# A change to a kernel

A Trainium2 kernel in raw Bass. Each change is traced through the code before it is run; then its result is given, and at the end why.

## The inputs

From the reference program:

~~~python
kernel_name = 'mk_flamingo_gated_d1_seqx_r4_4e5f4d'
~~~

The reference program's inputs, by name, type and shape:

~~~text
x: float32 [8, 256, 512]
ctx_2048: float32 [8, 256, 512]
mask_BxS2_bk0: bool [8, 256]
g_xattn: float32 [1]
g_ffn: float32 [1]
L0_ffn_w_router: float32 [8, 512]
L0_ffn_w_gate: float32 [8, 192, 512]
L0_ffn_w_up: float32 [8, 192, 512]
L0_ffn_w_down: float32 [8, 512, 192]
~~~

## The kernel

This version passes the check below. Parts that the changes do not touch are left out, as marked.

~~~python
import concourse.bass as bass
from concourse import mybir
from concourse.alu_op_type import AluOpType as ALU
from contextlib import ExitStack, nullcontext
B, S, D = 8, 256, 512
T = B * S
E, I = 8, 192
NTK = 16
NT = 39
NTP = 40
NF = 2 * T // 128
KC = 4
DW = 520
NB = 7
ROWS = T + 128 * NB
NU = 5 * E
NST = 8
SPLIT = [0, 1, 2] + [2] * 5 + [3, 2, 3, 2, 3, 2, 2]
EV = 2
VS = [(7, 4), (6, 4), (7, 0), (7, 1), (7, 2), (7, 3), (6, 0), (6, 1), (6, 2), (6, 3)]
NV = 5
VA = 3
NA = NU - 2 * NV
EB = 4
NE = 4 * EB - 7
NEP = (NE + 3) // 4 * 4
NL = 32
NXT = 7
EPS = 1e-5
DB = 6
GATHERS = [[6, 7, 8], [], [], [9], [10, 11], [12, 13]] + [[j + 8] for j in range(6, NT - 8)] + [[]] * 8
SIDES = [(2, 2, 5), (2, 2, 3), (1, 1, 2), (1, 1, 2), (2, 2, 2), (2, 2, 3), (1, 3, 4), (2, 1, 4)] + [(0, 0, 0)] * 31
AHEAD = 12
SCALE = float(D) ** -0.5
def flamingo(nc, x, ctxn, ctxt, mask, gates, wr, wgu, wd1, wd2, cst, cstb, out):
    fp32 = mybir.dt.float32
    f32r = mybir.dt.float32r
    bf16 = mybir.dt.bfloat16
    fp16 = mybir.dt.float16
    i32 = mybir.dt.int32
    u32 = mybir.dt.uint32
    ACT = mybir.ActivationFunctionType
    AX = mybir.AxisListType
    x2s = nc.dram_tensor("x2s", [T, DW], fp32, kind="Internal").ap()
    ctx = ExitStack()
    with ctx:
        def sb(name, shape, dt=fp32, where=None):
            return (where or ctx).enter_context(nc.sbuf_tensor(name, shape, dt))
        def pb(name):
            return ctx.enter_context(nc.psum_tensor(name, [128, 512], fp32))
        def sem(name):
            return ctx.enter_context(nc.semaphore(name))
        WGh = sb("WGh", [128, E, KC, 2 * I], f32r)
        WGl = sb("WGl", [128, E, KC, 2 * I], f32r)
        WD1h = sb("WD1h", [128, E, D], f32r)
        WD1l = sb("WD1l", [128, E, D], f32r)
        WD2 = sb("WD2", [128, E, D], f32r)
        WGhf = WGh[:].rearrange("p e k c -> p (e k c)")
        WGlf = WGl[:].rearrange("p e k c -> p (e k c)")
        CS = sb("CS", [128, 525])
        ident = CS[:, 0:128]
        io128 = CS[:, 128:256]
        tv = CS[:, 256:272]
        io8 = CS[:, 272:304].rearrange("p (i k e) -> p i k e", i=2, k=2)
        lte = CS[:, 320:336].rearrange("p (a e) -> p a e", a=2)
        lq = CS[:, 336:337]
        eq = CS[:, 337:338]
        rcol = CS[:, 338:339]
        eps2 = CS[:, 340:341]
        mhalf = CS[:, 341:342]
        io40 = CS[:, 342:382]
        padr = CS[:, 446:486]
        bit = CS[:, 486:516]
        euler = CS[:, 516:517]
        ones64 = CS[:, 382:446]
        CB = sb("CB", [128, 272], bf16)
        tri = CB[:, 0:128]
        onesb = CB[:, 128:256]
        idb = CB[:, 256:264]
        ebr = CB[:, 264:272]
        WR = sb("WR", [128, KC, E])
        rs1 = sb("rs1", [128, 16])
        rs2 = sb("rs2", [128, 16])
        nb1 = sb("nb1", [128, 16])
        nb2 = sb("nb2", [128, 16])
        mv1 = sb("mv1", [128, 16, 2])
        mv2 = sb("mv2", [128, 16, 2])
        st = sb("st", [128, 2, 6])
        nmx = sb("nmx", [128, 16])
        rsum = sb("rsum", [128, 16])
        rinv = sb("rinv", [128, 16])
        GB = sb("GB", [128, 10])
        comb = sb("comb", [128, 16, E])
        OHR = sb("OHR", [128, B + 1, 5, E], bf16)
        OH = OHR[:, :, 0:4, :].rearrange("p b (i k) e -> p b i k e", i=2)
        Rn = OHR[:, :, 4, :]
        ERE = sb("ERE", [1, NEP], i32)
        ERL = sb("ERL", [1, NL], i32)
        IXE = sb("IXE", [128, NEP], i32)
        IXI = sb("IXI", [128, NL], i32)
        IXG = sb("IXG", [128, NL], i32)
        TE = sb("TE", [1, NE - 1])
        ME = sb("ME", [1, NE - 1])
        TV = sb("TV", [1, NE - 1])
        TNE = sb("TNE", [1, 1], i32)
        TN = sb("TN", [1, 2], i32)
        LN = sb("LN", [1, 1], i32)
# ... lines 108 to 110 left out
        WS = sb("WS", [128, 2, 512])
        TA = sb("TA", [128, 4, 128], fp16)
        TB = sb("TB", [128, 4, 128], fp16)
# ... lines 114 to 141 left out
        TF = Y2T[0:1, 1, 0:30]
        TW = Y2T[0:1, 1, 32:62]
        ML = Y2T[0:1, 1, 64:94]
        EJ = sb("EJ", [128, NTP, E])
# ... lines 146 to 148 left out
        X = sb("X", [128, NXT, D], where=a)
        CT = sb("CT", [128, 2, KC, S], where=a)
        CX = sb("CX", [128, 2, 2, D], where=a)
        XL = sb("XL", [128, D], where=a)
        XLT = sb("XLT", [128, 2, KC, 128], where=a)
        P = sb("P", [128, 2, S], where=a)
        PT = sb("PT", [128, 2, 2, 128], where=a)
# ... lines 156 to 158 left out
        NX = 6
        XG = sb("XG", [128, NX, DW], where=b_)
# ... lines 161 to 163 left out
        SG = sb("SG", [128, 2, I], where=b_)
        H = sb("H", [128, 2, 256], where=b_)
# ... lines 166 to 168 left out
        YT = sb("YT", [128, 5, D], where=b_)
        b_.close()
        A0, A1, S0, S1, PO, PL, PC, PTB = [pb(n) for n in ("A0", "A1", "S0", "S1", "PO", "PL", "PC", "PTB")]
        SC = [S0, S1]
# ... lines 173 to 178 left out
        def yt(j):
            return YT[:, j % NB, :] if j % NB < 5 else WS[:, j % NB - 5, :]
        def xg(j):
            return (j + 2) % NX
# ... lines 183 to 270 left out
        def part(u):
            return VS[u - NA] if u >= NA else (u // 5, u % 5)
# ... lines 273 to 282 left out
        def units(s):
            return range(*[sum(SPLIT[:max(0, n)]) for n in (s, s + 1)])
        def rows(to, k):
            return to[k // 2 * S:(k // 2 + 1) * S, :].rearrange("(p i) d -> p i d", i=2)[:, k % 2, :]
        STEPS = NTK + 9
        def tiles_of(eng):
            eng.wait_ge(s_ln, 1)
            return eng.value_load(LN[0:1, 0:1], min_val=NF, max_val=NT)
        def lives(eng, n, j):
            return eng.If(n > j) if j >= NF else nullcontext()
        @block.sync
        def _(sp):
            def loadx(k):
                if k >= NXT:
                    sp.wait_ge(s_so[k % NXT], 16 * (k // NXT))
                    sp.wait_ge(s_y2, k - NXT + 1)
                sp.dma_start(X[:, k % NXT, :], x[k // 2][:, k % 2, :]).then_inc(s_x[k % NXT], 16)
            def loadct(b):
                if b >= 2:
                    sp.wait_ge(s_sc, 2 * (b - 1))
                sp.dma_start(CT[:, b % 2, :, :], ctxt[b]).then_inc(s_ct[b % 2], 16)
            def loadcx(b):
                if b >= 2:
                    sp.wait_ge(s_pv, 2 * (b - 1))
                sp.dma_start(CX[:, b % 2, :, :], ctxn[b]).then_inc(s_cx[b % 2], 16)
# ... lines 308 to 316 left out
            def loadv(u):
                sp.dma_start(wunit(u)[1], wunit(u)[0]).then_inc(s_wr[u - NA], 16)
# ... lines 319 to 362 left out
        def _(pool):
            pool.wait_ge(s_c, 16)
            last = [None]
            def settle():
                if last[0]:
                    pool.wait_ge(*last[0])
            def rstd(mv, k, rs, s_in, s_out):
                last[0] = (s_out, k + 1)
                pool.wait_ge(s_in, k + 1)
                pool.tensor_tensor(out=rs[:, k:k + 1], in0=mv[:, k, 1:2], in1=mhalf, op=ALU.pow).then_inc(s_out, 1)
            def lo(u):
                pool.wait_ge(s_wh, u + 1)
                _, raw, hi, low = wunit(u)
                half = part(u)[1] == 4
                p = slice(64, 128) if half else slice(0, 128)
                if half:
                    settle()
                pool.tensor_tensor(out=low, in0=raw[p], in1=hi[p].bitcast(fp32), op=ALU.subtract).then_inc(s_wl, 1)
                last[0] = (s_wl, u + 1)
                if half:
                    settle()
            def lov(u):
                n = u - NA - NV + 1
                pool.wait_ge(s_vh, n)
                _, raw, hi, low = wunit(u)
                pool.tensor_tensor(out=low, in0=raw, in1=hi.bitcast(fp32), op=ALU.subtract).then_inc(s_wx, 1)
                last[0] = (s_wx, n)
            def odds(b):
                pool.wait_ge(s_dd, b - DB + 1)
                pool.wait_ge(s_cb, b - 1)
                pool.tensor_tensor(out=e2[:, b % 2, :, 0], in0=euler.to_broadcast([128, 2]), in1=dd[:, :, 0], op=ALU.pow)\
                    .then_inc(s_e2, 1)
                last[0] = (s_e2, b + 1)
            def gather(j):
                if j >= NX:
                    pool.wait_ge(s_tx, j - NX + 1)
                    pool.wait_ge(s_cj, j - NX + 1)
                rows, at = (x2s[0:EB * S, :], IXE[:, j:j + 1]) if j < NE else (x2s, IXG[:, j - NE:j - NE + 1])
                pool.indirect_dma_start(out=XG[:, xg(j), :], out_offset=None, in_=rows,
                                        in_offset=bass.IndirectOffsetOnAxis(ap=at, axis=0))\
                    .then_inc(s_g[j % NX], 16)
            def landed(j):
                pool.wait_ge(s_add[j % NB], 16 * (j // NB + 1))
            def stored(*tiles):
                pool.wait_ge(s_y2, max(tiles) + 1)
                for k in tiles:
                    pool.wait_ge(s_so[k % NXT], 16 * (k // NXT + 1))
            def fence(j):
                bits, i = (early, j - 1) if j < NE else (turns[(j - NE - 1) // 15], (j - NE - 1) % 15)
                with pool.If((bits & (1 << i)) != 0):
                    landed(j - 1)
            rstd(mv1, 0, rs1, s_st1, s_rs1)
            rstd(mv1, 1, rs1, s_st1, s_rs1)
            for s in range(NTK + 1):
                for u in units(s - 1)[0:1]:
                    lo(u)
                if 0 <= s - 3:
                    rstd(mv2, s - 3, rs2, s_st2, s_rs2)
                for u in units(s - 1)[1:]:
                    lo(u)
                if s + 2 < NTK:
                    rstd(mv1, s + 2, rs1, s_st1, s_rs1)
                if VA <= s < VA + NV:
                    lov(NA + NV + s - VA)
            pool.wait_ge(s_ixe, 1)
            pool.wait_ge(s_sy[0], 16 * EB)
            pool.wait_ge(s_sy[1], 16 * EB)
            pool.wait_ge(s_scb[0], 16 * EB)
            stored(9, 10)
            gather(0)
            stored(11)
            gather(1)
            stored(12)
            gather(2)
            rstd(mv2, 14, rs2, s_st2, s_rs2)
            stored(13)
            gather(3)
            rstd(mv2, 15, rs2, s_st2, s_rs2)
            odds(6)
            stored(14, 15)
            for j in range(4, NX):
                gather(j)
            pool.wait_ge(s_tne, 1)
            early = pool.value_load(TNE[0:1, 0:1], min_val=0, max_val=(1 << 13) - 1)
            live = None
            for j in range(NT):
                with lives(pool, live, j):
                    if j == 1:
                        odds(7)
                    pool.wait_ge(s_y, j + 1)
                    if j >= 2:
                        landed(j - 2)
                    if j == NE:
                        landed(j - 1)
                    elif j:
                        fence(j)
                    to = IXE[:, j:j + 1] if j < NE else IXI[:, j - NE:j - NE + 1]
                    pool.indirect_dma_start(out=out, out_offset=bass.IndirectOffsetOnAxis(ap=to, axis=0),
                                            in_=yt(j), in_offset=None, compute_op=ALU.add)\
                        .then_inc(s_add[j % NB], 16)
                    if j + NX == NE:
                        pool.wait_ge(s_ixg, 1)
                        pool.wait_ge(s_sy[0], 16 * 8)
                        pool.wait_ge(s_sy[1], 16 * 8)
                        pool.wait_ge(s_scb[1], 16 * (B - EB))
                    for g in GATHERS[j]:
                        gather(g)
                    if j == NE - 1:
                        pool.wait_ge(s_tn, 1)
                        pool.wait_ge(s_ixi, 1)
                        turns = [pool.value_load(TN[0:1, g:g + 1], min_val=0, max_val=(1 << 15) - 1)
                                 for g in range(2)]
                        live = tiles_of(pool)
        @block.scalar
        def _(act):
            def store_y2(k):
                act.wait_ge(s_y2, k + 1)
                act.dma_start(rows(x2s, k)[:, 0:D], Y2[:, k % 2, :]).then_inc(s_sy[k % 2], 16)
            def store_x2(k):
                act.wait_ge(s_x2, k + 1)
                act.dma_start(rows(out, k), X[:, k % NXT, :]).then_inc(s_so[k % NXT], 16)
            act.wait_ge(s_m, 32)
            act.activation(gt[:, :], gr[:, :], ACT.Tanh).then_inc(s_gt, 1)
            def ev1(k):
                act.wait_ge(s_t1, k + 1)
                if k >= 2:
                    act.wait_ge(s_sc, k - 1)
                act.activation(XLT[:, k % 2, :, :], A0[:, :].rearrange("p (k c) -> p k c", k=KC), ACT.Copy, scale=SCALE)\
                    .then_inc(s_xt, 1)
            def exp(k):
                act.wait_ge(s_mx, k + 1)
                if k >= 2:
                    act.wait_ge(s_tp, k - 1)
                act.activation(P[:, k % 2, :], SC[k % 2][:, 0:S], ACT.Exp, bias=nmx[:, k:k + 1],
                               accum_out=rsum[:, k:k + 1]).then_inc(s_ex, 1)
            def evp(k):
                act.wait_ge(s_tp, k + 1)
                if k >= 2:
                    act.wait_ge(s_pv, k - 1)
                if k == 0:
                    act.wait_ge(s_gbc, 1)
                act.activation(PT[:, k % 2, :, :], SC[k % 2][:, 256:512].rearrange("p (k c) -> p k c", k=2),
                               ACT.Copy, scale=GB[:, k // 2:k // 2 + 1]).then_inc(s_pt, 1)
            def ev2(k):
                act.wait_ge(s_t2, k + 1)
                if k >= 1:
                    act.wait_ge(s_rt, k)
                act.activation(Y2T[:, :, :], A1[:, :].rearrange("p (k c) -> p k c", k=KC), ACT.Copy)\
                    .then_inc(s_y2t, 1)
            def xln(k):
                act.wait_ge(s_nb1, k + 1)
                if k:
                    act.wait_ge(s_t1, k)
                act.activation(XL[:, :], X[:, k % NXT, :], ACT.Identity, bias=nb1[:, k:k + 1],
                               scale=rs1[:, k:k + 1]).then_inc(s_xl, 1)
            def x2ln(k):
                act.wait_ge(s_nb2, k + 1)
                if k >= 2:
                    act.wait_ge(s_t2, k - 1)
                    act.wait_ge(s_sy[k % 2], 16 * (k // 2))
                act.activation(Y2[:, k % 2, :], X[:, k % NXT, :], ACT.Identity, bias=nb2[:, k:k + 1],
                               scale=rs2[:, k:k + 1]).then_inc(s_y2, 1)
            def hi(u):
                act.wait_ge(s_ws[u % NST], 16 * (u // NST + 1))
                act.activation(wunit(u)[2], wunit(u)[1], ACT.Copy).then_inc(s_wh, 1)
            def weigh(b):
                act.wait_ge(s_lc, b + 1)
                if b >= 2:
                    act.wait_ge(s_cb, b - 1)
                act.activation(e2[:, b % 2, 0, :], mx[:, 0, 0:1], ACT.Exp, scale=-1.0, bias=mx[:, 0, 1:2])
                act.activation(e2[:, b % 2, 1, :], mx[:, 1, 0:1], ACT.Exp, scale=-1.0, bias=mx[:, 1, 1:2])\
                    .then_inc(s_e2, 1)
                act.wait_ge(s_e2, b + 1)
                act.activation(den[:, b % 2, :, :], e2[:, b % 2, :, :], ACT.Identity, bias=ones64[:, 0:1])\
                    .then_inc(s_den, 1)
            def xhi(j):
                act.wait_ge(s_tx, j + 1)
                if j >= 2:
                    act.wait_ge(s_gu, j - 1)
                act.activation(XTh[:, j % 2, :, :], A0[:, :].rearrange("p (k c) -> p k c", k=KC),
                               ACT.Copy).then_inc(s_xh, 1)
            def silu(j):
                act.wait_ge(s_gu, j + 1)
                if j >= 2:
                    act.wait_ge(s_h, j - 1)
                act.activation(SG[:, j % 2, :], SC[j % 2][:, 0:I], ACT.Silu).then_inc(s_sg, 1)
            def hhi(j):
                act.wait_ge(s_th, j + 1)
                if j >= 2:
                    act.wait_ge(s_dn, j - 1)
                act.activation(HTh[:, j % 2, :, :], SC[j % 2][:, 0:256].rearrange("p (k c) -> p k c", k=2),
                               ACT.Copy).then_inc(s_hh, 1)
            def yev(j):
                act.wait_ge(s_dn, j + 1)
                act.wait_ge(s_cj, j + 1)
                if j >= NB:
                    act.wait_ge(s_add[j % NB], 16 * (j // NB))
                act.activation(yt(j), PO[:, :], ACT.Copy, scale=cj[:, j % 4:j % 4 + 1])\
                    .then_inc(s_y, 1)
            xln(0)
            for s in range(NTK + 1):
                if 0 <= s - 4 < NTK:
                    ev2(s - 4)
                if s < NTK:
                    ev1(s)
                if s + 1 < NTK:
                    xln(s + 1)
                if s == NTK:
                    evp(s - 2)
                if 0 <= s - 4:
                    store_y2(s - 4)
                if 0 <= s - 3:
                    store_x2(s - 3)
                if 0 <= s - 2 < NTK - 2:
                    evp(s - 2)
                if s >= 7 and s % 2 == 1 and (s - 7) // 2 < B:
                    weigh((s - 7) // 2)
                if 0 <= s - 3 < NTK:
                    x2ln(s - 3)
                if 0 <= s - 1 < NTK:
                    exp(s - 1)
                for u in units(s):
                    hi(u)
            evp(15)
            ev2(13)
            store_y2(13)
            weigh(5)
            act.activation(rsum[:, 0:1], rinv[:, 0:1], ACT.Silu)
            store_x2(14)
            x2ln(14)
            store_y2(14)
            xhi(0)
            ev2(14)
            store_x2(15)
            x2ln(15)
            store_y2(15)
            live = None
            for j in range(NT):
                with lives(act, live, j):
                    silu(j)
                    if j == AHEAD:
                        live = tiles_of(act)
                    if j + 1 < NT:
                        xhi(j + 1)
                    if j == 0:
                        ev2(15)
                    if j >= 1:
                        yev(j - 1)
                    hhi(j)
                    if j == 7:
                        act.wait_ge(s_ejp, 1)
                        act.wait_ge(s_er, 1)
                        act.activation(EJ[:, NE:NT, :],
                                       PL[:, 64:64 + (NT - NE) * E].rearrange("p (j e) -> p j e", e=E), ACT.Copy,
                                       scale=GB[:, 8:9]).then_inc(s_ej, 1)
            for j in range(NF, NT + 1):
                with act.If(live == j):
                    yev(j - 1)
        @block.vector
        def _(dve):
            chain = [0]
            def link(ins):
                chain[0] += 1
                ins.then_inc(s_d, 1)
                dve.wait_ge(s_d, chain[0])
            dve.memset(OHR[:, :, :, :], 0.0).then_inc(s_oh0, 1)
            dve.memset(mb[:, :], 0.0)
            dve.memset(sel[:, :], 0.0)
            link(dve.memset(gv[:, :], 0.0))
            def mark(ins):
                chain[0] += 1
                ins.then_inc(s_d, 1)
                return chain[0]
            def need(n):
                dve.wait_ge(s_d, n)
            def stats(src, mv, k, s_out):
                n = mark(dve.bn_stats(st[:, k % 2, :], src))
                yield
                need(n)
                n = mark(dve.bn_aggr(mv[:, k, :], st[:, k % 2, :]))
                yield
                need(n)
                dve.tensor_scalar(mv[:, k, 1:2], mv[:, k, 1:2], EPS, None, ALU.add).then_inc(s_out, 1)
                yield
            def st1(k):
                dve.wait_ge(s_x[k % NXT], 16 * (k // NXT + 1))
                yield from stats(X[:, k % NXT, :], mv1, k, s_st1)
            def nbias(mv, rs, nb, k, s_in, s_out):
                dve.wait_ge(s_in, k + 1)
                dve.tensor_scalar(nb[:, k:k + 1], mv[:, k, 0:1], rs[:, k:k + 1], -1.0, ALU.mult, ALU.mult)\
                    .then_inc(s_out, 1)
                yield
            def rowmax(k):
                dve.wait_ge(s_sc, k + 1)
                dve.reduce_max(nmx[:, k:k + 1], SC[k % 2][:, 0:S], AX.X, negate=True).then_inc(s_mx, 1)
                yield
                yield
            done = {}
            def norm(k):
                if k == 0:
                    dve.wait_ge(s_gb, 1)
                    dve.tensor_copy(GB[:, :], PC[:, 0:10]).then_inc(s_gbc, 1)
                    dve.wait_ge(s_gbc, 1)
                dve.wait_ge(s_ex, k + 1)
                done[k] = mark(dve.reciprocal(rinv[:, k:k + 1], rsum[:, k:k + 1]))
                yield
                yield
            def x2(k):
                need(done[k])
                dve.wait_ge(s_pv, k + 1)
                xt = X[:, k % NXT, :]
                dve.scalar_tensor_tensor(out=xt, in0=PO[:, :], scalar=rinv[:, k:k + 1], in1=xt,
                                         op0=ALU.mult, op1=ALU.add).then_inc(s_x2, 1)
                yield
                dve.wait_ge(s_x2, k + 1)
                yield from stats(xt, mv2, k, s_st2)
# ... lines 679 to 687 left out
            def low_v(u):
# ... lines 689 to 692 left out
                yield
            def top2(b):
                dve.wait_ge(s_rt, 2 * b + 2)
                if b:
                    dve.wait_ge(s_e2, min(b, DB))
                for i in range(2):
                    n = mark(dve.max(out=mx[:, i, :], in_=PL[:, 8 * i:8 * i + 8]))
                    yield
                need(n)
                for i in range(2):
                    last = dve.max_index(out=ix[:, i, :], in_max=mx[:, i, :], in_values=PL[:, 8 * i:8 * i + 8])
                    if i == 0:
                        yield
                last.then_inc(s_lc, 1)
                yield
                if b >= DB:
                    if b > DB:
                        dve.wait_ge(s_e2, b)
                    dve.tensor_tensor(dd[:, :, :], mx[:, :, 1:2], mx[:, :, 0:1], ALU.subtract).then_inc(s_dd, 1)
                    yield
                if b == 0:
                    dve.wait_ge(s_io, 1)
                if 2 <= b < DB:
                    dve.wait_ge(s_tab, b - 1)
                dve.wait_ge(s_lc, b + 1)
                dve.tensor_tensor(OH[:, b, :, :, :], iop if b < DB else io8, ix[:, :, 0:2].unsqueeze(3).to_broadcast([128, 2, 2, E]),
                                  ALU.is_equal).then_inc(s_hot, 1)
                yield
                dve.wait_ge(s_hot, b + 1)
                if b:
                    dve.wait_ge(s_rn, b)
                with nc.allow_low_precision(reason="whole numbers up to 32"):
                    dve.reduce_sum(Rn[:, b + 1, :], OHR[:, b, :, :].rearrange("p r e -> p e r"), AX.X)\
                        .then_inc(s_rn, 1)
                yield
            def slots(b):
                dve.wait_ge(s_cum, b + 1)
                n = mark(dve.tensor_tensor(pr, OH[:, b, :, :, :],
                                           PC[:, 0:16].rearrange("p (i e) -> p i e", i=2).unsqueeze(2)
                                           .to_broadcast([128, 2, 2, E]), ALU.mult))
                yield
                need(n)
                n = mark(dve.reduce_sum(sl, pr, AX.X))
                yield
                need(n)
                n = mark(dve.tensor_scalar(Qi[:, :, :], sl, 1.0 / 128, -0.49609375, ALU.mult, ALU.add))
                yield
                need(n)
                dve.scalar_tensor_tensor(out=rr[:, :, :], in0=Qi[:, :, :], scalar=-128.0, in1=sl,
                                         op0=ALU.mult, op1=ALU.add).then_inc(s_cr, 1)
                yield
                if b:
                    dve.wait_ge(s_tab, b)
                dve.tensor_tensor(TA[:, :, :], ioh.unsqueeze(1).to_broadcast([128, 4, 128]),
                                  Qi[:, :, :].rearrange("p i k -> p (i k)").unsqueeze(2).to_broadcast([128, 4, 128]),
                                  ALU.is_equal)
                yield
                dve.wait_ge(s_cr, b + 1)
                for i in range(2):
                    for k in range(2):
                        dve.tensor_scalar(TB[:, 2 * i + k, :], ioh, rr[:, i, k:k + 1],
                                          tv[:, 2 * b + i:2 * b + i + 1], ALU.is_equal, ALU.mult).then_inc(s_oh, 1)
                        yield
            def coefs(b):
                e, c, p = (e2[:, b % 2, :, :], ccp, pcp) if b < EB else (e2[:, b % 2, :, :], cc[:, :, :], pc[:, :, :, :])
                if b < EB:
                    dve.wait_ge(s_cum, b + 1)
                if b < DB:
                    dve.wait_ge(s_den, b + 1)
                else:
                    dve.wait_ge(s_e2, b + 1)
                    n = mark(dve.tensor_scalar(den[:, b % 2, :, :], e, 1.0, None, ALU.add))
                    yield
                    need(n)
                n = mark(dve.reciprocal(c[:, :, 0:1], den[:, b % 2, :, :]))
                yield
                need(n)
                n = mark(dve.tensor_tensor(c[:, :, 1:2], c[:, :, 0:1], e, ALU.mult))
                yield
                need(n)
                n = mark(dve.tensor_tensor(p, OH[:, b, :, :, :], c.unsqueeze(3).to_broadcast([128, 2, 2, E]), ALU.mult))
                yield
                need(n)
                if b < EB:
                    dve.reduce_sum(comb[:, 2 * b:2 * b + 2, :], p.rearrange("p i k e -> p i e k"), AX.X)\
                        .then_inc(s_cb, 1)
                else:
                    dve.tensor_tensor(comb[:, 2 * b:2 * b + 2, :], p[:, :, 0, :], p[:, :, 1, :], ALU.add)\
                        .then_inc(s_cb, 1)
                yield
            def chosen(turn, counts, half, lqx, n):
# ... lines 784 to 808 left out
                yield
            def braid(p, q):
                for _ in p:
                    next(q, None)
                    yield
                yield from q
            def queue(*parts):
                for p in parts:
                    yield from p
            side = []
            def weave(main, every):
                def step():
                    while side:
                        if next(side[0], side) is not side:
                            return
                        side.pop(0)
                wait = 0
                for _ in main:
                    for _ in range(wait):
                        step()
                    wait = 2 if every else 1
                while every > 1 and side:
                    step()
            for _ in st1(0):
# ... lines 833 to 842 left out
            dve.tensor_scalar(gv[:, 8:9], ident[0:B, 0:1], gt[:, 1:2], None, ALU.mult).then_inc(s_gv, 1)
            for _ in queue(st1(1), nbias(mv1, rs1, nb1, 1, s_rs1, s_nb1)):
                pass
            def table():
                dve.wait_ge(s_tab, EB)
                dve.tensor_copy(Tsb[:, :], PTB[:, 0:128]).then_inc(s_tsb, 1)
                yield
            def first_rows():
                dve.wait_ge(s_ixpe, 1)
                dve.tensor_scalar(IXE[:, :], A0[:, 0:NEP], float(T), float(T - 1), ALU.add, ALU.min)\
                    .then_inc(s_ixe, 1)
                yield
            def first_experts():
# ... lines 856 to 866 left out
                yield
            def taken():
                dve.wait_ge(s_ere, 1)
                n = mark(dve.tensor_tensor(TE[:, :], ERE[:, 1:NE], ERE[:, 0:NE - 1], ALU.not_equal))
                yield
                need(n)
                dve.wait_ge(s_inc, 1)
                n = mark(dve.tensor_tensor(TV[:, :], TE[:, :], ME[:, :], ALU.mult))
                yield
                need(n)
                n = mark(dve.tensor_tensor(TV[:, :], TV[:, :], bit[0:1, 0:NE - 1], ALU.mult))
                yield
                need(n)
                n = mark(dve.reduce_sum(TE[:, 0:1], TV[:, :], AX.X))
                yield
                need(n)
                dve.tensor_copy(TNE[:, :], TE[:, 0:1]).then_inc(s_tne, 1)
                yield
                dve.wait_ge(s_inc, 1)
                n = mark(dve.tensor_tensor(pn[:, :, :], lte, inc[:, :].unsqueeze(1).to_broadcast([128, 2, E]),
                                           ALU.mult))
                yield
                need(n)
                n = mark(dve.reduce_sum(sv[:, :], pn[:, :, :], AX.X))
                yield
                need(n)
                n = mark(dve.tensor_scalar(bad[:, :], sv[:, 1:2], lq, 1000.0, ALU.is_gt, ALU.mult))
                yield
                need(n)
                n = mark(dve.scalar_tensor_tensor(out=jq[:, :], in0=sv[:, 0:1], scalar=-1.0, in1=bad[:, :],
                                                  op0=ALU.mult, op1=ALU.add))
                yield
                need(n)
                lql_at.append(mark(dve.scalar_tensor_tensor(out=lql[:, :], in0=lq, scalar=sv[:, 1:2], in1=jq[:, :],
                                                            op0=ALU.subtract, op1=ALU.add)))
                yield
            def last_tiles():
                dve.wait_ge(s_tab, B)
                dve.tensor_tensor(Tsb[:, :], PTB[:, 0:128], Tsb[:, :], ALU.add).then_inc(s_tsb, 1)
                yield
                dve.wait_ge(s_ixp, 1)
                dve.tensor_scalar(IXG[:, :], PC[:, 0:NL], float(T), float(T - 1), ALU.add, ALU.min).then_inc(s_ixg, 1)
                yield
                n = mark(dve.scalar_tensor_tensor(out=zz, in0=PC[:, 0:NL], scalar=0.0, in1=padr[:, 0:NL],
                                                  op0=ALU.is_equal, op1=ALU.mult))
                yield
                need(n)
                dve.scalar_tensor_tensor(out=IXI[:, :], in0=PC[:, 0:NL], scalar=float(T), in1=zz,
                                         op0=ALU.add, op1=ALU.add).then_inc(s_ixi, 1)
                yield
                dve.wait_ge(s_ixg, 1)
                n = mark(dve.scalar_tensor_tensor(out=ML[:, :], in0=PC[0:1, 129:159], scalar=float(T),
                                                  in1=IXG[0:1, 0:30], op0=ALU.add, op1=ALU.is_ge))
                yield
                need(n)
                dve.wait_ge(s_ejp, 1)
                dve.tensor_copy(ERL[:, :], PL[0:1, 16:16 + NL]).then_inc(s_er, 1)
                yield
                n = mark(dve.reduce_sum(lnf[:, :], ntf[0:1, :], AX.X))
                yield
                need(n)
                dve.tensor_copy(LN[:, :], lnf[:, :]).then_inc(s_ln, 1)
                yield
                dve.wait_ge(s_er, 1)
                n = mark(dve.tensor_tensor(TF[:, :], ERL[:, 1:31], ERL[:, 0:30], ALU.not_equal))
                yield
                need(n)
                n = mark(dve.tensor_tensor(TW[:, :], TF[:, :], ML[:, :], ALU.mult))
                yield
                need(n)
                n = mark(dve.tensor_tensor(TW[:, :], TW[:, :], bit[0:1, :], ALU.mult))
                yield
                need(n)
                n = mark(dve.reduce_sum(TF[:, 0:2], TW[:, :].rearrange("p (g b) -> p g b", g=2), AX.X))
                yield
                need(n)
                dve.tensor_copy(TN[:, :], TF[:, 0:2]).then_inc(s_tn, 1)
                yield
            lql_at = []
            def whole():
                dve.wait_ge(s_cum, EB)
                yield from chosen(1, PC[:, 16:24], -0.49609375, lq, NE)
            def left():
                need(lql_at[0])
                dve.wait_ge(s_cum, B)
                yield from chosen(2, PC[:, 16:24], 0.49609375, lql[:, 0:1], NL)
            def xlo(j):
                dve.wait_ge(s_xh, j + 1)
                dve.tensor_tensor(XTl[:, j % 2, :, :], A0[:, :].rearrange("p (k c) -> p k c", k=KC),
                                  XTh[:, j % 2, :, :].bitcast(fp32), ALU.subtract).then_inc(s_xlo, 1)
            def mul(j):
                dve.wait_ge(s_sg, j + 1)
                if j >= 2:
                    dve.wait_ge(s_th, j - 1)
                dve.tensor_tensor(H[:, j % 2, 0:I], SG[:, j % 2, :], SC[j % 2][:, I:2 * I], ALU.mult)
                dve.tensor_tensor(H[:, j % 2, I:256], SG[:, j % 2, 128:I], SC[j % 2][:, I + 128:2 * I], ALU.mult)\
                    .then_inc(s_h, 1)
            def hlo(j):
                dve.wait_ge(s_hh, j + 1)
                dve.tensor_tensor(HTl[:, j % 2, :, :],
                                  SC[j % 2][:, 0:256].rearrange("p (k c) -> p k c", k=2),
                                  HTh[:, j % 2, :, :].bitcast(fp32), ALU.subtract).then_inc(s_hl, 1)
            def coef(j):
                if j >= 4:
                    dve.wait_ge(s_y, j - 3)
                link(dve.tensor_tensor(cj8[:, j % 2, :], XG[:, xg(j), D:DW], EJ[:, j, :], ALU.mult))
                dve.reduce_sum(cj[:, j % 4:j % 4 + 1], cj8[:, j % 2, :], AX.X).then_inc(s_cj, 1)
            for s in range(NTK + 1):
                main = []
                if 0 <= s - 3 < NTK:
                    main.append(x2(s - 3))
                if s == NTK:
                    main.append(table())
                if s + 2 < NTK:
                    main.append(st1(s + 2))
                if 0 <= s - 3 < NTK:
                    main.append(nbias(mv2, rs2, nb2, s - 3, s_rs2, s_nb2))
                if 0 <= s - 1 < NTK:
                    main.append(rowmax(s - 1))
                if s == NTK:
                    main.append(first_rows())
                if VA <= s < VA + NV:
                    main.append(round_v(NA + NV + s - VA))
                    main.append(round_v(NA + s - VA))
                if s + 2 < NTK:
                    main.append(nbias(mv1, rs1, nb1, s + 2, s_rs1, s_nb1))
                if 0 <= s - 1 < NTK:
                    main.append(norm(s - 1))
                if VA <= s < VA + NV:
                    main.append(low_v(NA + s - VA))
                if s == NTK:
                    main.append(first_experts())
                if s == NTK:
                    side.append(coefs(EB))
                if s >= 6 and s % 2 == 0:
                    side.append(top2((s - 6) // 2))
                if s >= 8 and s % 2 == 0 and s < NTK:
                    side.append(slots((s - 8) // 2))
                    side.append(coefs((s - 8) // 2))
                if s == 2 * EB + 7:
                    side.append(whole())
                weave(queue(*main), s >= 2 * EB + 6)
            def steps(n):
                for _ in range(n):
                    while side and next(side[0], side) is side:
                        side.pop(0)
            def first_xlo():
                xlo(0)
                yield
            side += [slots(4)]
            weave(queue(x2(14), nbias(mv2, rs2, nb2, 14, s_rs2, s_nb2)), False)
            side += [coefs(5), top2(6), taken()]
            weave(queue(x2(15), nbias(mv2, rs2, nb2, 15, s_rs2, s_nb2), first_xlo()), 2)
            side += [slots(5), coefs(6),
                     braid(slots(6), queue(top2(7), coefs(7))),
                     braid(slots(7), left()), last_tiles()]
            live = None
            for j in range(NT):
                with lives(dve, live, j):
                    mul(j)
                    if j == AHEAD:
                        live = tiles_of(dve)
                    steps(SIDES[j][0])
                    if j + 1 < NT:
                        xlo(j + 1)
                    dve.wait_ge(s_g[j % NX], 16 * (j // NX + 1))
                    if j == NE:
                        dve.wait_ge(s_ej, 1)
                    coef(j)
                    steps(SIDES[j][1])
                    hlo(j)
                    steps(SIDES[j][2])
        @block.tensor
        def _(pe):
            def warm(n, m=CB[:, 0:128]):
                for _ in range(n):
                    pe.matmul(S0[:, 0:128], m, m, start=True, stop=True)
            def t1(k):
                pe.wait_ge(s_xl, k + 1)
                if k:
                    pe.wait_ge(s_xt, k)
                for c in range(KC):
                    m = pe.transpose(A0[:, 128 * c:128 * c + 128], XL[:, 128 * c:128 * c + 128], ident)
                m.then_inc(s_t1, 1)
            def tp(k):
                pe.wait_ge(s_ex, k + 1)
                for c in range(2):
                    m = pe.transpose(SC[k % 2][:, 256 + 128 * c:384 + 128 * c],
                                     P[:, k % 2, 128 * c:128 * c + 128], ident)
                m.then_inc(s_tp, 1)
            def score(k):
                b = k // 2
                pe.wait_ge(s_xt, k + 1)
                pe.wait_ge(s_ct[b % 2], 16 * (b // 2 + 1))
                if k >= 2:
                    pe.wait_ge(s_pt, k - 1)
                pe.matmul(SC[k % 2][:, 0:S], idb[:, b:b + 1].to_broadcast([128, 128]), mb[:, :], start=True, stop=False)
                for c in range(KC):
                    m = pe.matmul(SC[k % 2][:, 0:S], XLT[:, k % 2, c, :], CT[:, b % 2, c, :],
                                  start=False, stop=(c == KC - 1))
                m.then_inc(s_sc, 1)
            def pv(k):
                b = k // 2
                pe.wait_ge(s_pt, k + 1)
                pe.wait_ge(s_cx[b % 2], 16 * (b // 2 + 1))
                if k:
                    pe.wait_ge(s_x2, k)
                for c in range(2):
                    m = pe.matmul(PO[:, :], PT[:, k % 2, c, :], CX[:, b % 2, c, :], start=(c == 0), stop=(c == 1))
                m.then_inc(s_pv, 1)
            def t2(k):
                pe.wait_ge(s_y2, k + 1)
                if k:
                    pe.wait_ge(s_y2t, k)
                for c in range(KC):
                    m = pe.transpose(A1[:, 128 * c:128 * c + 128], Y2[:, k % 2, 128 * c:128 * c + 128], ident)
                m.then_inc(s_t2, 1)
            def rt(k):
                pe.wait_ge(s_y2t, k + 1)
                b, i = k // 2, k % 2
                if i == 0 and b:
                    pe.wait_ge(s_lc, b)
                for c in range(KC):
                    m = pe.matmul(PL[:, 8 * i:8 * i + 8], Y2T[:, c, :], WR[:, c, :], start=(c == 0), stop=(c == KC - 1))
                m.then_inc(s_rt, 1)
            def cum(b):
                pe.wait_ge(s_hot, b + 1)
                if b:
                    pe.wait_ge(s_rn, b)
                    pe.wait_ge(s_cr, b)
                    pe.wait_ge(s_cb, min(b, EB))
                else:
                    pe.wait_ge(s_gbc, 1)
                if b == EB:
                    pe.wait_ge(s_nti, 1)
                for i in range(2):
                    o = PC[:, 8 * i:8 * i + 8]
                    pe.matmul(o, onesb, ebr, start=True, stop=False)
                    pe.matmul(o, onesb, Rn[:, b, :], start=False, stop=False)
                    for k in range(2):
                        if i:
                            pe.matmul(o, onesb, OH[:, b, 0, k, :], start=False, stop=False)
                        m = pe.matmul(o, tri, OH[:, b, i, k, :], start=False, stop=(k == 1))
                if b in (EB - 1, B - 1):
                    pe.wait_ge(s_rn, b + 1)
                    m = pe.matmul(PC[:, 16:24], onesb, Rn[:, b + 1, :], start=True, stop=True)
                m.then_inc(s_cum, 1)
            def tab(b):
                pe.wait_ge(s_oh, 4 * b + 4)
                if b == EB:
                    pe.wait_ge(s_tsb, 1)
                for n in range(4):
                    m = pe.matmul(PTB[:, 0:128], TA[:, n, :], TB[:, n, :], start=(b in (0, EB) and n == 0),
                                  stop=(b in (EB - 1, B - 1) and n == 3))
                m.then_inc(s_tab, 1)
# ... lines 1122 to 1140 left out
            def last_rows():
                pe.wait_ge(s_cr, B)
                pe.wait_ge(s_tsb, 2)
                pe.matmul(PC[:, 0:NL], Tsb[:, :], sel[:, :], start=True, stop=True)
                pe.matmul(PC[0:1, 128:128 + NL], Tsb[:, 127:128], sel[:, :], start=True, stop=True)\
                    .then_inc(s_ixp, 1)
            for s in range(NTK):
# ... lines 1148 to 1164 left out
                if s >= 4:
                    rt(s - 4)
                if s >= 2:
                    pv(s - 2)
                if s >= 3:
                    t2(s - 3)
                if s >= 7 and s % 2 == 1 and s < 2 * EB + 7:
                    cum((s - 7) // 2)
                if s >= 9 and s % 2 == 1:
                    tab((s - 9) // 2)
            tp(14)
            score(15)
            first_list()
            pv(14)
            tp(15)
            cum(4)
            rt(12)
            t2(13)
            def experts(j, numbers, i):
                found = nc.values_load_multi_w_load_instructions(
                    numbers[0:1, i:i + 4], engines=[mybir.EngineType.PE], min_val=0, max_val=E - 1,
                    skip_runtime_bounds_check_because="each is a column number below E, picked by a one-hot product")[1]
                return {j + i: found[i] for i in range(4)}
            def tx(j):
                pe.wait_ge(s_g[j % NX], 16 * (j // NX + 1))
                if j:
                    pe.wait_ge(s_xlo, j)
                for c in range(KC):
                    m = pe.transpose(A0[:, 128 * c:128 * c + 128],
                                     XG[:, xg(j), 128 * c:128 * c + 128], ident)
                m.then_inc(s_tx, 1)
            def gu(j, e):
                if j >= 2:
                    pe.wait_ge(s_hl, j - 1)
                o = SC[j % 2][:, 0:2 * I]
                pe.wait_ge(s_xh, j + 1)
                for c in range(KC):
                    pe.matmul(o, XTh[:, j % 2, c, :], WGh[:, bass.ds(e, 1), c, :], start=(c == 0), stop=False)
                    pe.matmul(o, XTh[:, j % 2, c, :], WGl[:, bass.ds(e, 1), c, :], start=False, stop=False)
                pe.wait_ge(s_xlo, j + 1)
                for c in range(KC):
                    m = pe.matmul(o, XTl[:, j % 2, c, :], WGh[:, bass.ds(e, 1), c, :], start=False, stop=(c == KC - 1))
                m.then_inc(s_gu, 1)
            def th(j):
                pe.wait_ge(s_h, j + 1)
                o = SC[j % 2]
                for c in range(2):
                    m = pe.transpose(o[:, 128 * c:128 * c + 128], H[:, j % 2, 128 * c:128 * c + 128], ident)
                m.then_inc(s_th, 1)
            def down(j, e):
                o = PO[:, :]
                if j:
                    pe.wait_ge(s_y, j)
                else:
                    pe.wait_ge(s_x2, NTK)
                pe.wait_ge(s_hh, j + 1)
                pe.matmul(o, HTh[:, j % 2, 0, :], WD1h[:, bass.ds(e, 1), :], start=True, stop=False)
                pe.matmul(o, HTh[:, j % 2, 0, :], WD1l[:, bass.ds(e, 1), :], start=False, stop=False)
                pe.matmul(o, HTh[:, j % 2, 1, :], WD2[:, bass.ds(e, 1), :], start=False, stop=False)
                pe.wait_ge(s_hl, j + 1)
                pe.matmul(o, HTl[:, j % 2, 0, :], WD1h[:, bass.ds(e, 1), :], start=False, stop=False)
                pe.matmul(o, HTl[:, j % 2, 1, :], WD2[:, bass.ds(e, 1), :], start=False, stop=True)\
                    .then_inc(s_dn, 1)
            pe.wait_ge(s_ere, 1)
            own, live = experts(0, ERE, 0), None
            pv(15)
            rt(13)
            pe.wait_ge(s_ixe, 1)
            pe.wait_ge(s_eje, 1)
            pe.wait_ge(s_inc, 1)
            tx(0)
            t2(14)
            for j in range(NT):
                with lives(pe, live, j):
                    if j == 0:
                        pe.wait_ge(s_wl, NA)
                        pe.wait_ge(s_wv, NV)
                        pe.wait_ge(s_wx, NV)
                    gu(j, own[j])
                    if j + 1 < NT:
                        tx(j + 1)
                    if j == 0:
                        t2(15)
                        rt(14)
                        cum(5)
                    if j == 2:
                        tab(5)
                        cum(6)
                    if j == 4:
                        cum(7)
                    if j == 5:
                        tab(6)
                    if j == 6:
                        last_list()
                        tab(7)
                    if j % 2 == 1 and 2 * j + 2 < NEP:
                        own.update(experts(2 * j + 2, ERE, 2 * j + 2))
                    if j == NE - 1:
                        pe.wait_ge(s_er, 1)
                    if j >= NE - 1 and (j - NE) % 2 == 1 and 2 * (j - NE) + 2 < NT - NE:
                        i = 2 * (j - NE) + 2
                        own.update(experts(NE + i, ERL, i))
                    if j == AHEAD + NT - NF:
                        live = tiles_of(pe)
                    if j >= 1:
                        down(j - 1, own[j - 1])
                    if j == 1:
                        rt(15)
                    if j == 6:
                        last_rows()
                    th(j)
                    if j == 0:
                        tab(4)
            for j in range(NF, NT + 1):
                with pe.If(live == j):
                    down(j - 1, own[j - 1])
def _consts():
    import numpy as np
    c = np.zeros((128, 525), np.float32)
    p = np.arange(128)
    c[:, 0:128] = np.eye(128)
    c[:, 128:256] = p[None, :]
    for k in range(16):
        c[:, 256 + k] = (k // 2) * 256 + 2 * p + k % 2 - 2048
    c[:, 272:304] = np.tile(np.arange(8), 4)[None, :]
    c[:, 320:328] = np.arange(8)[None, :] < (p // 16)[:, None]
    c[:, 328:336] = np.arange(8)[None, :] == (p // 16)[:, None]
    c[:, 336] = p % 16
    c[:, 337] = p // 16
    c[:, 338] = p
    c[:, 341] = -0.5
    c[:, 342:382] = np.arange(40)[None, :]
    c[:, 382:446] = 1.0
    c[:, 446:486] = p[:, None] + 128 * (np.arange(40) % NB)[None, :]
    c[:, 486:516] = 2.0 ** (np.arange(30) % 15)[None, :]
    c[:, 516] = np.e
    return c
def kernel(**inputs):
    import numpy as np
    import concourse.bacc as bacc
    from concourse.bass_utils import run_bass_kernel_spmd
    g = {k: np.asarray(v) for k, v in inputs.items()}
    x = np.ascontiguousarray(g["x"].reshape(B, 128, 2, D))
    ctx = g["ctx_2048"].reshape(B, 128, 2, D)
    ctxn = np.ascontiguousarray(ctx)
    ctxt = np.ascontiguousarray(ctx.reshape(B, 128, 2, KC, 128).transpose(0, 4, 3, 2, 1).reshape(B, 128, KC, S))
    mask = np.ascontiguousarray(g["mask_BxS2_bk0"].reshape(B, 128, 2).transpose(0, 2, 1))
    gates = np.concatenate([g["g_xattn"].reshape(1, 1), g["g_ffn"].reshape(1, 1)], axis=1)
    gates = np.ascontiguousarray(np.repeat(gates, B, axis=0))
    wr = np.ascontiguousarray(g["L0_ffn_w_router"].reshape(E, KC, 128).transpose(2, 1, 0))
    wgu = np.concatenate([g["L0_ffn_w_gate"], g["L0_ffn_w_up"]], axis=1)
    wgu = wgu.reshape(E, 2 * I, KC, 128).transpose(3, 0, 2, 1).reshape(128, 24, 512)
    wgu = np.ascontiguousarray(wgu.transpose(1, 0, 2))
    wd = g["L0_ffn_w_down"].transpose(0, 2, 1)
    wd1 = np.ascontiguousarray(wd[:, 0:128, :])
    wd2 = np.ascontiguousarray(np.concatenate([wd[:, 128:192, :], wd[:, 128:192, :]], axis=1))
    cb = np.zeros((128, 272), np.float32)
    cb[:, 0:128] = np.triu(np.ones((128, 128)), 1)
    cb[:, 128:256] = 1.0
    cb[0:8, 256:264] = np.eye(8)
    cb[:, 264:272] = np.arange(8) * 16
    bf = mybir.dt.np(mybir.dt.bfloat16)
    arrays = {
        "x": x, "ctxn": ctxn, "ctxt": ctxt, "mask": mask.reshape(B, S), "gates": gates, "wr": wr,
        "wgu": wgu, "wd1": wd1, "wd2": wd2, "cst": _consts(), "cstb": cb.astype(bf),
    }
    nc = bacc.Bacc("TRN2", target_bir_lowering=False, num_devices=1)
    feed, args = {}, []
    for name, v in arrays.items():
        feed[f"in_{name}"] = v
        args.append(nc.dram_tensor(f"in_{name}", v.shape, mybir.dt.from_np(v.dtype), kind="ExternalInput").ap())
    args.append(nc.dram_tensor("out_0", (ROWS, D), mybir.dt.float32, kind="ExternalOutput").ap())
    flamingo(nc, *args)
    r = run_bass_kernel_spmd(nc, [feed], core_ids=[0])
    return r.results[0]["out_0"][0:T].reshape(B, S, D)
~~~

## The check

Each version is built for the chip and then run in the instruction-level simulator with its race detector on. The run must end, and the outputs must be finite and agree with the reference within bounds. A version can fail by a data race, a semaphore race, a deadlock, NaN or inf, wrong values, a read of memory that it has not written, or a refusal by the build. The simulator fills memory that was never written with NaN and refuses most reads of bytes that still belong to an earlier tile.

## Change 1, to the kernel above

~~~diff
--- before.py
+++ after.py
@@ -27,7 +27,7 @@
 NL = 32
 NXT = 7
 EPS = 1e-5
-DB = 6
+DB = 5
 GATHERS = [[6, 7, 8], [], [], [9], [10, 11], [12, 13]] + [[j + 8] for j in range(6, NT - 8)] + [[]] * 8
 SIDES = [(2, 2, 5), (2, 2, 3), (1, 1, 2), (1, 1, 2), (2, 2, 2), (2, 2, 3), (1, 3, 4), (2, 1, 4)] + [(0, 0, 0)] * 31
 AHEAD = 12
@@ -438,7 +438,7 @@
             stored(13)
             gather(3)
             rstd(mv2, 15, rs2, s_st2, s_rs2)
-            odds(6)
+            odds(5)
             stored(14, 15)
             for j in range(4, NX):
                 gather(j)
@@ -447,7 +447,9 @@
             live = None
             for j in range(NT):
                 with lives(pool, live, j):
-                    if j == 1:
+                    if j == 0:
+                        odds(6)
+                    if j == 2:
                         odds(7)
                     pool.wait_ge(s_y, j + 1)
                     if j >= 2:
@@ -583,16 +585,14 @@
                     exp(s - 1)
                 for u in units(s):
                     hi(u)
+            act.activation(rsum[:, 0:1], rinv[:, 0:1], ACT.Silu)
             evp(15)
             ev2(13)
             store_y2(13)
-            weigh(5)
-            act.activation(rsum[:, 0:1], rinv[:, 0:1], ACT.Silu)
             store_x2(14)
+            xhi(0)
             x2ln(14)
             store_y2(14)
-            xhi(0)
-            ev2(14)
             store_x2(15)
             x2ln(15)
             store_y2(15)
@@ -604,8 +604,8 @@
                         live = tiles_of(act)
                     if j + 1 < NT:
                         xhi(j + 1)
-                    if j == 0:
-                        ev2(15)
+                    if j < 2:
+                        ev2(14 + j)
                     if j >= 1:
                         yev(j - 1)
                     hhi(j)
@@ -1015,9 +1015,9 @@
                 yield
             side += [slots(4)]
             weave(queue(x2(14), nbias(mv2, rs2, nb2, 14, s_rs2, s_nb2)), False)
-            side += [coefs(5), top2(6), taken()]
+            side += [taken()]
             weave(queue(x2(15), nbias(mv2, rs2, nb2, 15, s_rs2, s_nb2), first_xlo()), 2)
-            side += [slots(5), coefs(6),
+            side += [top2(6), slots(5), coefs(5), coefs(6),
                      braid(slots(6), queue(top2(7), coefs(7))),
                      braid(slots(7), left()), last_tiles()]
             live = None
@@ -1228,12 +1228,10 @@
             pe.wait_ge(s_ere, 1)
             own, live = experts(0, ERE, 0), None
             pv(15)
-            rt(13)
             pe.wait_ge(s_ixe, 1)
             pe.wait_ge(s_eje, 1)
             pe.wait_ge(s_inc, 1)
             tx(0)
-            t2(14)
             for j in range(NT):
                 with lives(pe, live, j):
                     if j == 0:
@@ -1244,8 +1242,8 @@
                     if j + 1 < NT:
                         tx(j + 1)
                     if j == 0:
-                        t2(15)
-                        rt(14)
+                        rt(13)
+                        t2(14)
                         cum(5)
                     if j == 2:
                         tab(5)
@@ -1268,12 +1266,13 @@
                         live = tiles_of(pe)
                     if j >= 1:
                         down(j - 1, own[j - 1])
-                    if j == 1:
-                        rt(15)
+                    if j in (1, 2):
+                        rt(13 + j)
                     if j == 6:
                         last_rows()
                     th(j)
                     if j == 0:
+                        t2(15)
                         tab(4)
             for j in range(NF, NT + 1):
                 with pe.If(live == j):
~~~

### Trace

1. Hunks in order.
   - `DB` 6→5: selects the paths in `top2`, `coefs` and `odds` (e2, den, dd, iop/io8; s_dd, s_e2, s_den).
   - Pool: `odds(6)` becomes `odds(5)` before the loop. `odds(6)` goes to j=0 and `odds(7)` to j=2.
   - ACT: `weigh(5)` is removed, the dummy Silu and `xhi(0)` move up, and `ev2(14)` moves to j=0 and `ev2(15)` to j=1 (A0, A1, Y2T; s_y2t).
   - DVE: side list. `coefs(5), top2(6)` leave the drained weave, and the list for the tile loop becomes `top2(6), slots(5), coefs(5), coefs(6), braid..., braid..., last_tiles`. `SIDES` is context and does not change.
   - PE: `rt(13)` and `t2(14)` move to j=0, `t2(15)` goes after `th(0)`, `rt(14)` to j=1 and `rt(15)` to j=2.

2. e2 and s_e2. ACT's `weigh(b)` in the loop runs at s=7,9,11,13,15, so b=0..4 and s_e2 reaches 5. `top2(5)` waits `s_e2 >= min(5,5)=5`, then writes dd (s_dd=1). `odds(5)` waits `s_dd >= 1` and `s_cb >= 4`, and raises s_e2 to 6. Can ACT's and Pool's increments mix? No: Pool's is behind s_dd, which is behind s_e2=5. `top2(6)` rewrites dd after `dve.wait_ge(s_e2, b)` with b=6, so `odds(5)` has finished reading. `coefs(5)` now waits `s_e2 >= 6` and computes den on DVE. e2 slot 1 was last read in `coefs(3)`, covered by `s_cb >= 4`. These edges are ordered.

3. Before the loop: can `rt(12)` hang? It waits `s_lc >= 6`, from `top2(5)`. The extra dd yield of `top2(5)` comes after `last.then_inc(s_lc, 1)`, so the count of side steps up to s_lc is the same as before, and `coefs(4)` still has 4<DB. The printed counts put nothing new ahead of it. The second weave has every=2, so `while every > 1 and side: step()` drains `slots(4)` and `taken()`. The body of `chosen` is left out, but its position in the list does not change here.

4. ACT and PE at the seam. `xhi(0)` waits s_tx≥1, and `tx(0)` no longer sits behind `rt(13)`. A0 was last read by `first_experts` (s_inc, awaited by PE). `x2ln(15)` waits `s_t2 >= 14`, from `t2(13)`, still before the loop. `t2(14)` at j=0 waits s_y2≥15 and s_y2t≥14. `ev2(14)` waits s_rt≥14 from `rt(13)`, also at j=0 and issued before `t2(14)`. `t2(15)` after `th(0)` waits s_y2t≥15, which ACT issues before `hhi(0)`. `ev2(15)` at j=1 waits s_rt≥15 from `rt(14)`. PE issues that after `down(0)`, which needs s_hh≥1 and s_hl≥1, both from j=0, so no cycle there.

5. Side steps available. `steps(n)` makes n productive `next` calls. Cumulative budget from `SIDES`: j=0: 9; j=1: 16; j=2: 20; j=3: 24; j=4: 30 (2 before `xlo`, 2 after `coef`, 2 after `hlo`); j=5: 37; j=6: 45; j=7: 52; then zero.

6. Side steps needed, counting yields.
   - `top2(b>=DB)`: max 2, max_index 2, dd 1, is_equal 1, Rn 1 = 7.
   - `slots`: pr, sl, Qi, rr, TA, four TB = 9.
   - `coefs(b>=DB)`: den, reciprocal, mult, p, comb = 5.
   - List: top2(6) is steps 1-7, slots(5) 8-16, coefs(5) 17-21, coefs(6) 22-26. The first braid starts at step 27; each of its first seven steps advances one slots(6) step and one top2(7) step.
   - So top2(7) reaches `s_lc` at step 30, dd at 31, `s_hot` (=8) at 32. Before the change only 14 steps stood ahead of the braid.

7. Early trips with these numbers. j=0: top2(6) needs s_rt≥14, and PE issues `rt(13)` after `tx(1)`, which needs only `xlo(0)` and the gather. Steps 8-9 need s_cum≥6; `cum(5)` at j=0 needs s_hot≥6 (top2(5), drained) and s_cr≥5 (slots(4), drained). Pool's `odds(6)` needs s_dd≥2, at step 5, in j=0. `rt(14)` at j=1 needs s_lc≥7, at step 4, met. j=2: `tab(5)` needs s_oh≥24, at step 16, the end of DVE's j=1. `cum(6)` needs s_hot≥7 (step 6) and s_cr≥6 (step 11), met. Trips 0-3 run through.

8. Pool's `odds(7)` at j=2 waits s_dd≥3, at step 31, in DVE's j=5. Does that close a cycle by itself? Gathers 0-8 are already issued by then, and `yev` waits for s_add only from j≥7, so this alone would be only a delay.

9. j=4 on PE. The order is `gu(4)`, `tx(5)`, `if j == 4: cum(7)`, `down(3)`, `th(4)`. `cum(7)` begins `pe.wait_ge(s_hot, b + 1)`, i.e. s_hot≥8, met only by step 32. It also waits s_cr≥7, the fourth step of slots(6), step 30.

10. j=4 on DVE. 24 steps are done before this trip. `mul(4)`, steps 25-26, `xlo(5)`, `coef(4)`, steps 27-28, then `hlo(4)`: `dve.wait_ge(s_hh, j + 1)` = 5. ACT's `hhi(4)` waits `s_th, j + 1` = 5. `th(4)` stands behind `cum(7)` in PE's instruction stream. Steps 29-30 come after `hlo(4)` and step 32 in j=5. So: DVE waits for ACT, ACT for PE, PE for DVE. Does any other place supply s_hot=8? Only `ALU.is_equal).then_inc(s_hot, 1)` in top2(7). The cycle is closed and does not depend on timing.

11. Old count at the same place: s_hot=8 came at step 14+6=20, the end of j=2, well before `cum(7)`. That agrees with the base kernel running.

12. A second fault, independent of the first. `last_tiles` has 13 steps (Tsb, IXG, zz, IXI, ML, ERL, lnf, LN, TF, TW, TW, TF, TN). The list needs at least 7+9+5+5+12+9+13 = 60 steps, whatever the omitted `chosen` yields, against 52. `s_er`, `s_ln` and `s_tn` would never be raised, and ACT's `s_er` wait at j=7 would hang. Before, the minimum was 9+5+12+9+13 = 48, which fits.

13. Weighing. The ordering of e2, dd and den holds, and no unordered access was found in the moved `rt`/`t2`/`ev2` calls. The cycle at tile 4 through s_hot, s_th and s_hh is certain on every schedule and comes first. The unfinished `last_tiles` would hang the kernel even without it. The forecast is that the run stops in a deadlock.

Verdict before the run: it deadlocks (chance of passing: 3 in 100).

### Result

The version deadlocked.

~~~text
DeadlockException: Deadlock detected!
simulate(): machine quiescent with 10 timeline(s) still parked — deadlock:
  Core 0: ACT waits for PE, PE waits for DVE, DVE waits for ACT.
  The program has branches, so an instruction said to be still to come may never run.
  Core 0: ACT is stuck at I-1644 (EventSemaphore, just before kernel.py:562): s_dn (Sem220) is 3 and must be >= 4. PE I-4614 (Matmult, kernel.py:1226) would add 1, but comes 21 instructions after I-4583, where PE is stuck; 42 more instructions would add to it.
  Core 0: PE is stuck at I-4583 (EventSemaphore, just before kernel.py:1104): s_hot (Sem152) is 7 and must be >= 8. DVE I-2983 (TensorTensor, kernel.py:718) would add 1, but comes 11 instructions after I-2964, where DVE is stuck.
  Core 0: DVE is stuck at I-2964 (TensorTensor, kernel.py:966): s_hh (Sem218) is 4 and must be >= 5. ACT I-1648 (Activation, kernel.py:555) would add 1, but comes 3 instructions after I-1644, where ACT is stuck; 34 more instructions would add to it.
  Core 0: PL is stuck at I-494 (EventSemaphore, just before kernel.py:393): s_dd (Sem149) is 2 and must be >= 3. DVE I-2979 (TensorTensor, kernel.py:711) would add 1, but comes 9 instructions after I-2964, where DVE is stuck.
  Co
~~~

## Trying a fix

Steps 9 and 10 found it: PE's `s_hot` 7 of 8, DVE's `s_hh` 4 of 5. Twelve more listed steps need twelve more in `SIDES`; rows 0 and 1 restore the base lead from row 2 onward.

~~~diff
--- before.py
+++ after.py
@@ -30,5 +30,5 @@
 DB = 5
 GATHERS = [[6, 7, 8], [], [], [9], [10, 11], [12, 13]] + [[j + 8] for j in range(6, NT - 8)] + [[]] * 8
-SIDES = [(2, 2, 5), (2, 2, 3), (1, 1, 2), (1, 1, 2), (2, 2, 2), (2, 2, 3), (1, 3, 4), (2, 1, 4)] + [(0, 0, 0)] * 31
+SIDES = [(4, 4, 7), (4, 4, 5), (1, 1, 2), (1, 1, 2), (2, 2, 2), (2, 2, 3), (1, 3, 4), (2, 1, 4)] + [(0, 0, 0)] * 31
 AHEAD = 12
 SCALE = float(D) ** -0.5
~~~

`s_hot` 8 now comes at step 32, the end of trip 2, and `s_rn` 8 at 33 in trip 3, both before `hlo(4)`. The total is 64 against at least 60, the base margin. Step 27 needs `rt(15)` and `cum(6)`, reachable after `hlo(1)`; step 34 needs `odds(7)`, reachable after `coef(2)`. Left-out aliases could still hide a race in later trips, but a pass is likely. Chance of passing: 86 in 100.

The patched version passed the check.

The run confirms that the enlarged rows 0 and 1 of `SIDES` end the deadlock, and no race showed in the later trips; the patched version was not run on a chip. The patch cures the fault and keeps every line of change 1. It gives up some spread: twelve more side steps now stand between the tile work of trips 0 and 1. Neither row was tested alone, and the count of `chosen` stays unprinted. The forecast's "reachable after `coef(2)`" is incomplete: `odds(7)` also waits for s_dd≥3 from step 31, which now comes after `hlo(2)`, still ahead of step 34.

## Why change 1 failed

The rule is that each engine's stream is in order, so an increment must stand, in its own engine's stream, ahead of every wait there that cannot end without it. The code gives the counts. In the base kernel `top2(6)` and `coefs(5)` were drained before the loop, so s_hot reached 8 at step 20. Change 1 moves it to step 32, in trip 5, behind `hlo(4)`, which cannot end until `cum(7)` has seen s_hot at 8. A chip would hang too (not run); the Trainium skill's page on debugging hangs names unsatisfiable semaphore waits as a cause.

The trace in hindsight. The forecast was right. Steps 9 and 10 decided it, on the counts of steps 5 and 6, and the recount agrees. Step 9 leaves out one wait that is also unmet: `cum(7)` needs s_rn≥8 too, which the list raises at step 33. Step 10 is incomplete: it names `hhi(4)` and s_th, while ACT stops earlier in the same trip, at `yev(3)` on s_dn, because `down(3)` also stands behind `cum(7)`; the cycle of engines is the same. The message settles step 7 (trips 0-3 run through on PE, ACT and DVE) and shows Pool at the s_dd wait of step 8. Step 12 is a minimum that leaves out anything `chosen` yields beyond 9: 60 steps against 52, not run by itself. The patched version has 64 for the same list.

To carry over. When a change moves generator work into a loop that issues a fixed number of steps per trip, recount the step at which each semaphore increment is issued against the trip in which another engine waits for it, and the whole list against the whole budget.
